# A change to a kernel

A Trainium2 kernel in raw Bass. Each change is traced through the code before it is run; then its result is given, and at the end why.

## The inputs

From the reference program:

~~~python
kernel_name = 'mk_prb_d1_jaxref_r8_8b0793'
~~~

The reference program's inputs, by name, type and shape:

~~~text
L0_attn_x: float32 [8, 512, 128]
L0_attn_Wq_down: float32 [128, 1024]
L0_attn_Wk_down: float32 [128, 1024]
L0_attn_Wv_down: float32 [128, 1024]
L0_attn_Wq_up_c: float32 [64, 4]
L0_attn_Wq_up_e: float32 [64, 4]
L0_attn_Wk_up_c: float32 [64, 4]
L0_attn_Wk_up_e: float32 [64, 4]
L0_attn_Wv_up: float32 [64, 8]
L0_attn_Wc: float32 [128, 128]
L0_ffn_Wqkv: float32 [6, 128, 3072]
L0_ffn_q_scale: float32 [6, 64]
L0_ffn_k_scale: float32 [6, 64]
L0_ffn_Wo: float32 [6, 1024, 128]
L0_ffn_ln_g: float32 [6, 128]
L0_ffn_ln_b: float32 [6, 128]
L0_ffn_W1: float32 [6, 128, 682]
L0_ffn_b1: float32 [6, 682]
L0_ffn_W2: float32 [6, 341, 128]
L0_ffn_b2: float32 [6, 128]
~~~

## The kernel

This version passes the check below. Parts that the changes do not touch are left out, as marked.

~~~python
import math
from contextlib import ExitStack
import numpy as np
import concourse.bass as bass
from concourse import mybir
F32, F32R, BF16 = mybir.dt.float32, mybir.dt.float32r, mybir.dt.bfloat16
ACT = mybir.ActivationFunctionType
ALU = mybir.AluOpType
AX = mybir.AxisListType
P = 128
B, T, C = 8, 512, 128
TT = T // P
NTOK = B * T
HEADS, DA, LAT = 16, 8, 64
DEPTH, D, WIN = 6, 64, 32
HP = HEADS // 2
INNER = HEADS * D
FF = 341
FCH = [(0, 128), (128, 128), (256, FF - 256)]
MASKED = -1.0e30
# ... lines 21 to 23 left out
def shape_constants():
# ... lines 25 to 50 left out
    row, key = np.arange(P), np.arange(2 * WIN)
# ... lines 52 to 54 left out
    lmask = np.stack([np.tile(np.where(np.concatenate([m, ok], 1), 0.0, MASKED), (1, HP // 2)) for m in (first, ok)], 1)
    tri = np.where(np.arange(P)[None] <= np.arange(P)[:, None], 0.0, MASKED)
    bf = mybir.dt.np(BF16)
# ... lines 58 to 64 stand in the diff
    ctx = ExitStack()
    with ctx:
        def sb(name, shape, dt=F32):
            return ctx.enter_context(nc.sbuf_tensor("sb_" + name, [P] + shape, dt))
        def sem(name):
# ... lines 70 to 76 stand in the diff
        xT = sb("xT", [NTOK])
        ident = sb("ident", [P])
# ... lines 79 to 85 stand in the diff
        wo_bd = sb("wo_bd", [HP, 2, C])
        wvo = sb("wvo", [HEADS, C])
        w1_hi, w1_lo = sb("w1_hi", [2 * FF], F32R), sb("w1_lo", [2 * FF], F32R)
        w2_hi, w2_lo = sb("w2_hi", [3, C], F32R), sb("w2_lo", [3, C], F32R)
# ... lines 90 to 93 left out
        qks = sb("qks", [2, 2, D])
        xs = sb("xs", [WIN + T])
        xwin = sb("xwin", [TT, 2, 4, P], F32R)
# ... lines 97 to 101 left out
        at = [0]
        def take(*shape):
            n = int(np.prod(shape))
            v = area[:, at[0]:at[0] + n]
            at[0] += n
            if len(shape) == 1:
                return v
            names = " ".join("abcde"[:len(shape)])
            return v.rearrange(f"p ({names}) -> p {names}", **dict(zip("abcde", shape)))
# ... lines 111 to 118 left out
        at[0] = 0
# ... lines 120 to 123 left out
        ld, lrs = take(B, T), take(B, T)
        at[0] = at_ln
        gg = take(2, 3, 512)
        uu = take(2, 3, 512)
# ... lines 128 to 143 stand in the diff
        xtok = area[:, 0:NTOK].rearrange("p (n c) -> p n c", c=C)
        lx = xn_all.rearrange("p (b t) -> p b t", t=T)
        final = area[:, AREA - 2 * NTOK:AREA].rearrange("p (s b t c) -> p s b t c", s=2, b=B, t=TT)
        lnm, lnv, lnr = sb("lnm", [NTOK // P]), sb("lnv", [NTOK // P]), sb("lnr", [NTOK // P])
        mlp = p2[:, :, :, :, :].rearrange("p a b c d -> p (a b c d)").rearrange("p (s e t) -> p s e t", s=2, e=2)
# ... lines 149 to 158 stand in the diff
        chunks += [ptT[:, i // 2, 4 * (i % 2):4 * (i % 2) + 4, :].rearrange("p a b -> p (a b)") for i in range(4)]
        uu_hi = [chunks[0:3], chunks[3:6]]
        uu_lo = [chunks[6:9], chunks[9:12]]
        spare = sb("spare", [28])
        banks = ctx.enter_context(nc.psum_tensor("bank", [P, 8, 512], F32))
        ps = [banks[:, i, :] for i in range(8)]
        pj, rbank, sbank, tbank, ybank, mbank = ps[0:2], ps[2], ps[3], ps[4], ps[5:7], ps[7]
        S = {n: sem(n) for n in (
# ... lines 167 to 175 stand in the diff
            "xwt", "xwev", "oo", "xupd",
            "lx", "lx_zero", "lmean", "ldif", "lsq", "lvar", "lln", "lrs", "lmul", "xn", "mhi", "mlo", "gate", "gelu", "aa",
# ... lines 178 to 189 left out
        def behind(t, i, part, lag):
            s = t - lag
# ... lines 192 to 212 stand in the diff
        @block.sync
        def _(sp):
# ... lines 215 to 224 stand in the diff
                sp.dma_start(dst, ins[name]).then_inc(S["c_weights"], 16)
            sp.dma_start(wc, ins["Wc"]).then_inc(S["c_weights"], 16)
            sp.dma_start(crot, ins["c_crot"]).then_inc(S["c_weights"], 16)
# ... lines 228 to 276 stand in the diff
                sp.wait_ge(S["wvo_mm"], l * 4)
                sp.dma_start(wqk_raw, ins["Wqkv"][source][:, 0:2 * INNER]).then_inc(S["w_loaded"], 16)
                sp.dma_start(wv_raw, ins["WvT"][source]).then_inc(S["w_loaded"], 16)
                sp.dma_start(wo_bd[0:64, :, 0, :], ins["Wo"][source][0]).then_inc(S["w_loaded"], 16)
                sp.dma_start(wo_bd[64:128, :, 1, :], ins["Wo"][source][1]).then_inc(S["w_loaded"], 16)
# ... lines 282 to 290 stand in the diff
                for j, (f0, fn) in enumerate(FCH):
                    sp.dma_start(b1[0:fn, j:j + 1], ins["b1"][l][f0:f0 + fn, :]).then_inc(S["w_loaded2"], 16)
                    sp.dma_start(b1[0:fn, 3 + j:4 + j], ins["b1"][l][FF + f0:FF + f0 + fn, :]).then_inc(S["w_loaded2"], 16)
                sp.wait_ge(S["xupd"], (l + 1) * (2 * B))
                sp.dma_start(w1, ins["W1"][l]).then_inc(S["w1_loaded"], 16)
                for j, (f0, fn) in enumerate(FCH):
                    sp.dma_start(w2[0:fn, j, :], ins["W2"][l][f0:f0 + fn, :]).then_inc(S["w2_loaded"], 16)
# ... lines 298 to 303 left out
        def _(pe):
            def mm(o, a, b, start=True, stop=True):
                return nc.tensor.matmul(o, a, b, start=start, stop=stop, skip_group_check=True)
            def split3(o, a_hi, a_lo, b_hi, b_lo):
# ... lines 308 to 314 stand in the diff
                    for i, (up, n) in enumerate(((upq, 16), (upk, 16), (upv, 8))):
                        for hp in range(HP):
                            m = mm(ps[4 + i][:, hp * 2 * n:(hp + 1) * 2 * n], wd[:, i, hp, :],
# ... lines 318 to 327 left out
            def bank_m(*op):
                need(pe, "m_free", m_at[op])
                return ps[7]
            def project_causal(a, i):
                mm(bank_m("rope", a, i), wcomb[:, i, :], xT[:, a * T:(a + 1) * T]).then_inc(S["c_proj"], 1)
            def causal_values(a):
                o = bank_m("v", a)
                for t in range(TT):
                    m = mm(o[:, t * P:(t + 1) * P], xT[:, a * T + t * P:a * T + (t + 1) * P], wcomb[:, 4, :])
                m.then_inc(S["v_mm"], 1)
            def turn_max(n):
# ... lines 339 to 448 stand in the diff
                    if b >= 4:
                        pe.wait_ge(S["ldif"], l * B + b - 3)
                    mm(ps[b % 4][:, :], avg[:, :], lx[:, b, :]).then_inc(S["lmean"], 1)
                def variance(b):
# ... lines 453 to 455 left out
                    mm(ps[4 + b % 4][:, :], avg[:, :], lx[:, b, :]).then_inc(S["lvar"], 1)
                pe.wait_ge(S["gelu"], l * (3 * B))
                def step(t, i, part):
# ... lines 459 to 528 left out
                    def weigh(lag, wp):
                        if not (v := behind(t, i, part, lag)):
                            return
                        tt, bt = v
                        m_ = g_of(bt) * 8 + 2 * tt + wp
                        pe.wait_ge(S["ptev"], m_ + 1)
                        pe.wait_ge(S["xwev"], g_of(bt) * 4 + tt + 1)
                        pe.wait_ge(S["yev0"], m_)
                        pe.wait_ge(S["yev1"], m_)
                        for part_ in range(2):
                            cols = slice(256 * part_, 256 * part_ + 256)
                            for w2_ in range(2):
                                keys = slice(64 * w2_, 64 * w2_ + 64)
                                m = mm(ybank[w2_][:, cols], xw[keys, tt, wp, :], pT[keys, wp, cols])
                                if part_:
                                    m.then_inc(S["yy"], 1)
# ... lines 545 to 633 left out
            for b in range(B):
                pe.wait_ge(S["mx"], (layers - 1) * B + (b + 1 if b < 6 else B))
                for t in range(TT):
                    c0 = b * T + t * P
# ... lines 638 to 640 left out
        def _(act):
            def copy(o, i):
                return nc.scalar.activation(o, i, ACT.Copy)
            nc.scalar.preload_act_table_set("natural_log_exp_and_others")
            act.wait_ge(S["eps_set"], 1)
            def turned_tokens(b):
                act.wait_ge(S["xn_tr"], b + 1)
                copy(xT[:, b * T:(b + 1) * T], ps[b % 4][:, :]).then_inc(S["xT_ready"], 1)
            for q in range(4):
# ... lines 650 to 655 left out
                tiles = slice(8 * q, 8 * q + 8)
# ... lines 657 to 660 left out
                nc.scalar.activation(lnr[:, tiles], lnr[:, tiles], ACT.Exp, scale=-0.5).then_inc(S["ln0_rstd"], 1)
# ... lines 662 to 673 left out
            copy(wcomb[:, 4, :].rearrange("p (r g d) -> p g r d", r=4, g=4),
# ... lines 675 to 723 stand in the diff
                def heads_of_tokens(tt, bt):
                    g = (l * B + bt) * 4 + tt
                    act.wait_ge(S["xs_part"], g + 1)
                    c0 = WIN + tt * P
                    copy(xs_hi[:, tt, :], xs[:, c0:c0 + P]).then_inc(S["xs_high"], 1)
# ... lines 729 to 884 left out
        def _(dve):
            tt_, ts_ = nc.vector.tensor_tensor, nc.vector.tensor_scalar
# ... lines 887 to 903 left out
            for q in range(4):
                tiles = slice(8 * q, 8 * q + 8)
                dve.wait_ge(S[f"xload{q}"], 16)
                nc.vector.tensor_reduce(lnm[:, tiles], xtok[:, tiles, :], AX.X, ALU.add).then_inc(S["ln0_mean"], 1)
                dve.wait_ge(S["ln0_mean"], 2 * q + 1)
                ts_(lnm[:, tiles], lnm[:, tiles], -1.0 / C, None, ALU.mult).then_inc(S["ln0_mean"], 1)
                if q:
                    normalise_tokens(q - 1)
# ... lines 912 to 918 stand in the diff
                i = 2 * side + stage
                if stage == 0:
                    dve.wait_ge(S["c_proj"], a * 4 + i + 1)
                    need(dve, "c_split", a * 4 + 2 * side)
                    tt_(ra, ps[7], crot[:, 2 * side, :], ALU.mult).then_inc(S["m_free"], 1)
                elif stage == 1:
                    dve.wait_ge(S["c_proj"], a * 4 + i + 1)
                    tt_(rb_, ps[7], crot[:, 2 * side + 1, :], ALU.mult).then_inc(S["m_free"], 1)
                elif stage == 2:
# ... lines 928 to 934 stand in the diff
                else:
                    dve.wait_ge(S["c_split"], a * 4 + 2 * side + 1)
# ... lines 937 to 979 stand in the diff
                for c in range(4):
                    w = slice(c * 512, (c + 1) * 512)
                    dve.wait_ge(S["w_split_h"], 4 * l + c + 1)
                    tt_(wqk_lo[:, w], wqk_raw[:, w], wqk_hi[:, w].bitcast(F32), ALU.subtract).then_inc(S["w_split"], 2)
# ... lines 984 to 989 left out
            with dve.Fori(0, layers) as l:
                def deviation(b):
                    dve.wait_ge(S["lmean"], l * B + b + 1)
                    dve.wait_ge(S["lx"], l * B + b + 1)
                    tt_(ld[:, b, :], lx[:, b, :], ps[b % 4][:, :], ALU.subtract).then_inc(S["ldif"], 1)
                def shift_tokens(b):
                    nc.vector.tensor_copy(lx[0:64, b, :], xT[0:64, b * T:(b + 1) * T])
                    nc.vector.tensor_copy(lx[64:128, b, 1:T], xT[64:128, b * T:(b + 1) * T - 1]).then_inc(S["lx"], 1)
                def load_tile(tt, bt, again):
# ... lines 999 to 1002 left out
                    c0, base = WIN + tt * P, bt * T + tt * P
# ... lines 1004 to 1007 left out
                def rests_of_tile(tt, bt):
                    g = (l * B + bt) * 4 + tt
                    c0 = WIN + tt * P
# ... lines 1011 to 1013 left out
                def step(t, i, part):
# ... lines 1015 to 1072 left out
                    def update():
# ... lines 1074 to 1079 left out
                        dst = xT[:, bass.ds(bt * T + hf * 256, 256)]
# ... lines 1081 to 1146 left out
                def add_result(n, batch, e):
                    dve.wait_ge(S["down"], n + 1)
                    dst = xT[:, bass.ds(batch * T, T)]
# ... lines 1150 to 1168 left out
            for b in range(B):
                dve.wait_ge(S["f_tr"], b + 1)
                tt_(final[:, 1, b, :, :], ps[b][:, :].rearrange("p (t c) -> p t c", t=TT), final[:, 0, b, :, :], ALU.add)\
                    .then_inc(S["f_sum"], 1)
# ... lines 1173 to 1183 stand in the diff
            nc.gpsimd.memset(kT[:, :, 0:WIN], 0.0).then_inc(S["kT_zero"], 1)
# ... lines 1185 to 1237 left out
def kernel(L0_attn_x, L0_attn_Wq_down, L0_attn_Wk_down, L0_attn_Wv_down, L0_attn_Wq_up_c, L0_attn_Wq_up_e,
# ... lines 1239 to 1245 left out
    def two_heads(parts):
        n = sum(p.shape[1] for p in parts)
        o = np.zeros((P, 2, n), f32)
        o[0:LAT, 0], o[LAT:P, 1] = np.concatenate(parts, 1), np.concatenate(parts, 1)
        return o
    swap4, zero4 = [1, 0, 3, 2], np.zeros((LAT, 4), f32)
    qc, qe, kc, ke, vu = (np.asarray(a) for a in (L0_attn_Wq_up_c, L0_attn_Wq_up_e, L0_attn_Wk_up_c, L0_attn_Wk_up_e,
                                                  L0_attn_Wv_up))
    W, W1, W2 = np.asarray(L0_ffn_Wqkv), np.asarray(L0_ffn_W1), np.asarray(L0_ffn_W2)
    Wo = np.asarray(L0_ffn_Wo).reshape(DEPTH, HP, 2, D, C).transpose(0, 2, 3, 1, 4)
    WvT = W[:, :, 2 * INNER:].transpose(0, 2, 1).reshape(DEPTH, HP, P, C).transpose(0, 2, 1, 3)
# ... lines 1257 to 1266 stand in the diff
    }
    arrays = {k: np.ascontiguousarray(v) for k, v in arrays.items()}
    nc = bacc.Bacc("TRN2", target_bir_lowering=False, num_devices=1)
    ins = {k: nc.dram_tensor("in_" + k, v.shape, mybir.dt.from_np(v.dtype), kind="ExternalInput").ap()
# ... lines 1271 to 1275 left out
~~~

## The check

Each version is built for the chip and then run in the instruction-level simulator with its race detector on. The run must end, and the outputs must be finite and agree with the reference within bounds. A version can fail by a data race, a semaphore race, a deadlock, NaN or inf, wrong values, a read of memory that it has not written, or a refusal by the build. The simulator fills memory that was never written with NaN and refuses most reads of bytes that still belong to an earlier tile.

## Change 1, to the kernel above

~~~diff
--- before.py
+++ after.py
@@ -58,7 +58,10 @@
     return {
         "c_rot": rot, "c_crot": crot, "c_lmask": lmask.astype(bf), "c_tri": tri.astype(bf),
         "c_id": np.eye(P, dtype=f32), "c_idb": np.eye(P, dtype=f32).astype(bf),
-        "c_rows": np.stack([np.zeros(P), np.where(np.arange(P) % DA < 2, 1.0, 0.0)], 1).astype(f32),
+        "c_rows": np.stack([np.zeros(P), (np.arange(P) % DA < 2) * (np.arange(P) // DA % 2 == 0),
+                            np.arange(P) // 32 % 2 == 0, np.arange(P) // 32 % 2 == 1], 1).astype(f32),
+        "c_swap": np.stack([np.roll(np.eye(P, dtype=f32), P // 2, 0), np.roll(tri, P // 2, 0)], 1).astype(bf),
+        "c_perm": (np.arange(P)[:, None] == 16 * (np.arange(P) // 16) + DA + np.arange(P) % DA).astype(f32),
         "c_avg": np.full((P, P), 1.0 / C, f32),
     }
 def build(nc, ins, out, layers=DEPTH):
@@ -70,7 +73,7 @@
             return ctx.enter_context(nc.semaphore("s_" + name))
         scratch = nc.dram_tensor("x_plus_causal", [B, TT, P, C], F32, kind="Internal").ap()
         xd = ins["x"].rearrange("b (t p) c -> b p t c", p=P)
-        qk_rows = nc.dram_tensor("qk_rows", [2, P, 4, T], F32R, kind="Internal").ap().bitcast(F32)
+        qk_rows = nc.dram_tensor("qk_rows", [2, 2, P, 4, T], F32R, kind="Internal").ap().bitcast(F32)
         mx_rows = nc.dram_tensor("max_rows", [2, 2, 16, P], F32R, kind="Internal").ap().bitcast(F32)
         scr = scratch.rearrange("b t p c -> b p t c")
         od = out.rearrange("b (t p) c -> b p t c", p=P)
@@ -79,7 +82,7 @@
         identb = sb("identb", [P], BF16)
         lmask = sb("lmask", [2, HP * 2 * WIN], BF16)
         tri = sb("tri", [P], BF16)
-        krows = sb("krows", [2])
+        krows = sb("krows", [4])
         avg = sb("avg", [P])
         eps, guard = sb("eps", [1]), sb("guard", [2])
         wqk_hi, wqk_lo = sb("wqk_hi", [2 * INNER], F32R), sb("wqk_lo", [2 * INNER], F32R)
@@ -128,16 +131,17 @@
         assert at[0] <= AREA - 4096 - HP * (WIN + T)
         at[0] = 0
         et0, et1, et2 = take(4, T), take(4, T - P), take(4, T - P)
-        v32 = take(2, TT * 4, 4 * (32 + DA))
+        v32 = take(2, TT * 4 * 2, 2, 32)
         crot = take(4, T)
         ra, rb_ = take(T), take(T)
-        ysum, yraw, yT = take(T), take(T), take(T)
+        ysum, yraw, yT = take(T), take(T), take(2, T)
         xb = take(T)
         wcomb = take(5, P)
         upq, upk, upv = take(2, 16), take(2, 16), take(2, 8)
-        wc = take(C)
+        wc, perm = take(2, C), take(P)
         nmx = take(2, 32)
-        ones32 = take(4, 32)
+        swapped_halves = take(2, P // 2).bitcast(BF16)
+        identb2, tri2 = swapped_halves[:, 0, :], swapped_halves[:, 1, :]
         xres = take(2, TT, C)
         wd = take(3, HP, P)
         assert at[0] <= AREA
@@ -149,10 +153,9 @@
         mlp_hi, mlp_lo = mlp[:, 0], mlp[:, 1]
         split_qk = mlp
         stacks = xwin[:, :, :, :, :].rearrange("p a b c d -> p (a b c d)").rearrange("p (s g t) -> p s g t", s=2, g=4)
-        stack_q = [xwin[:, 0:2, :, :, :].rearrange("p a b c d -> p (a b c d)").rearrange("p (g t) -> p g t", g=4),
-                   wqk_hi[:, :].rearrange("p (g t) -> p g t", g=4)]
-        stack_k = [xwin[:, 2:4, :, :, :].rearrange("p a b c d -> p (a b c d)").rearrange("p (g t) -> p g t", g=4),
-                   wqk_lo[:, :].rearrange("p (g t) -> p g t", g=4)]
+        qm = xwin[:, :, :, :, :].rearrange("p a b c d -> p (a b c d)").rearrange("p (n x t) -> p n x t", n=4, x=2)
+        stack_q = wqk_hi[:, :].rearrange("p (g t) -> p g t", g=4)
+        stack_k = wqk_lo[:, :].rearrange("p (g t) -> p g t", g=4)
         mrows = ptT[:, :, 0:2, :]
         xs_hi, xs_lo = xwin[:, :, 0, 0, :], xwin[:, :, 1, 0, :]
         chunks = [stacks[:, i // 4, i % 4, :] for i in range(8)]
@@ -167,9 +170,10 @@
             "const", "xload0", "xload1", "xload2", "xload3", "c_weights", "eps_set", "wo_zero", "w_loaded", "w_loaded2", "w1_loaded", "w2_loaded",
             "wcomb_mm", "wcomb_ready",
             "ln0_mean", "ln0_sq", "ln0_rstd", "ln0_x", "xn_tr", "xT_ready", "xs_zero",
-            "rows_set", "rows_out", "qk_out", "mx_out", "v32_zero", "nmx_zero", "ones_set", "c_proj", "c_rope", "c_split", "stack0", "stack1", "stack2", "stack3", "v_mm",
+            "rows_set", "rows_out0", "rows_out1", "qk_out", "mx_out", "v32_zero", "v32_set", "nmx_zero", "c_proj", "c_rope", "c_split",
+            "stack_q0", "stack_q1", "stack_q2", "stack_q3", "stack_k0", "stack_k1", "stack_k2", "stack_k3", "qm_ready", "v_mm", "v_half",
             "m_free", "c_s1", "c_max", "c_mt", "c_mh", "mrow0", "mrow1", "mrow2", "mrow3",
-            "c_s2", "c_exp", "c_pv", "c_lns", "c_inv", "c_yraw", "yT_ready", "ca_mm", "res_in", "ca_out",
+            "c_s2", "c_exp", "c_pv", "c_perm", "c_inv", "c_yraw", "yT_ready", "ca_mm", "res_in", "ca_out",
             "kT_zero", "w_split", "w_split_h", "w_split_a", "rots_ready", "wvo_mm", "wvo_ready", "xs_part", "xs_high", "xs_ready",
             "proj", "sq", "rotd", "ssq", "ssq_raw", "guard_set", "ln_part", "rn", "add", "qn", "tr", "ev", "score",
             "smax", "sub", "exp", "ssum", "srec", "pn", "pt", "ptev", "yy", "yev0", "yev1",
@@ -192,21 +196,22 @@
             if (part == 0 and s < 0) or (part == 2 and s >= 2 * TT):
                 return None
             return s % TT, i + s // TT
-        FULL = 2 * 16
         SLOTS = B * 4
-        m_order = []
-        for it in range(-2, B):
-            for hg in range(4):
-                if 0 <= 4 * it + 3 + hg < SLOTS:
-                    m_order.append(("max", 4 * it + 3 + hg))
-                if hg < 2 and it + 2 < B:
-                    m_order += [("rope", it + 2, 2 * hg), ("rope", it + 2, 2 * hg + 1)]
-                if hg == 2 and it >= 1:
-                    m_order.append(("out", it - 1))
-                if hg == 2 and 0 <= it + 1 < B:
-                    m_order.append(("v", it + 1))
-        m_order.append(("out", B - 1))
-        m_at = {op: n for n, op in enumerate(m_order)}
+        FIRST, LAST = -7, 4 * (B - 1) + 9
+        def valid(a):
+            return 0 <= a < B
+        def slot(n):
+            return 0 <= n < SLOTS
+        m_at = {}
+        for s in range(FIRST, LAST + 1):
+            for name, there in ((("max", s - 1), slot(s - 1)),
+                                ((("v", s // 4), ("out", (s - 9) // 4), ("rope", (s + 6) // 4, 1), ("rope", (s + 5) // 4, 2))[s % 4],
+                                 valid((s // 4, (s - 9) // 4, (s + 6) // 4, (s + 5) // 4)[s % 4])),
+                                ((("perm", (s - 4) // 4, 0), ("rope", (s + 7) // 4, 0), ("perm", (s - 6) // 4, 1),
+                                  ("rope", (s + 5) // 4, 3))[s % 4],
+                                 valid(((s - 4) // 4, (s + 7) // 4, (s - 6) // 4, (s + 5) // 4)[s % 4]))):
+                if there:
+                    m_at[name] = len(m_at)
         def need(eng, name, v):
             if not isinstance(v, int) or v > 0:
                 eng.wait_ge(S[name], v)
@@ -215,10 +220,11 @@
             tokens = ins["x"].rearrange("b (t p) c -> p (b t) c", p=P)
             for q in range(4):
                 sp.dma_start(xtok[:, 8 * q:8 * q + 8, :], tokens[:, 8 * q:8 * q + 8, :]).then_inc(S[f"xload{q}"], 16)
-            for dst, name in ((ident, "c_id"), (identb, "c_idb"), (tri, "c_tri"), (krows, "c_rows"), (avg, "c_avg")):
+            for dst, name in ((ident, "c_id"), (identb, "c_idb"), (tri, "c_tri"), (krows, "c_rows"), (perm, "c_perm"), (avg, "c_avg")):
                 sp.dma_start(dst[:, :], ins[name]).then_inc(S["const"], 16)
             sp.dma_start(lmask[:, :, :], ins["c_lmask"]).then_inc(S["const"], 16)
             sp.dma_start(rot[:, :, :, :], ins["c_rot"]).then_inc(S["const"], 16)
+            sp.dma_start(swapped_halves, ins["c_swap"]).then_inc(S["const"], 16)
             for i, name in enumerate(("wqdT", "wkdT", "wvdT")):
                 sp.dma_start(wd[:, i, :, :], ins[name]).then_inc(S["c_weights"], 16)
             for dst, name in ((upq, "upq"), (upk, "upk"), (upv, "upv")):
@@ -228,49 +234,48 @@
             sp.dma_start(xres[:, 0, :, :], xd[0]).then_inc(S["res_in"], 16)
             for side in range(2):
                 sp.wait_ge(S["rows_set"], side + 1)
-                sp.dma_start(qk_rows[side, :, 3, :], split_qk[:, side, 0, :].bitcast(F32)).then_inc(S["rows_out"], 16)
+                for buffer in range(2):
+                    sp.dma_start(qk_rows[buffer, side, :, 3, :], split_qk[:, side, 0, :].bitcast(F32)).then_inc(S[f"rows_out{side}"], 16)
             def split_out(a):
                 sp.wait_ge(S["c_split"], 4 * a + 4)
-                sp.wait_ge(S["rows_out"], 2 * 16)
-                for hg in range(4):
-                    need(sp, f"stack{hg}", FULL * a)
                 for term in range(3):
-                    sp.dma_start(qk_rows[0, :, term, :], split_qk[:, 0, term // 2, :].bitcast(F32)).then_inc(S["qk_out"], 16)
-                    sp.dma_start(qk_rows[1, :, term, :], split_qk[:, 1, term % 2, :].bitcast(F32)).then_inc(S["qk_out"], 16)
-            def stack(a, hg):
+                    sp.dma_start(qk_rows[a % 2, 0, :, term, :], split_qk[:, 0, term // 2, :].bitcast(F32)).then_inc(S["qk_out"], 16)
+                    sp.dma_start(qk_rows[a % 2, 1, :, term, :], split_qk[:, 1, term % 2, :].bitcast(F32)).then_inc(S["qk_out"], 16)
+            def stack(n, side, stk, name):
+                a, hg = n // 4, n % 4
+                sp.wait_ge(S["rows_out0"], 2 * 16)
+                sp.wait_ge(S["rows_out1"], 2 * 16)
                 sp.wait_ge(S["qk_out"], 6 * 16 * (a + 1))
-                if a >= 2:
-                    sp.wait_ge(S["c_s2"], 12 * (4 * (a - 2) + hg + 1))
-                for side, stk in enumerate((stack_q[a % 2], stack_k[a % 2])):
-                    sp.dma_start(stk[:, hg, :].bitcast(F32), qk_rows[side, 32 * hg:32 * hg + 32, :, :].rearrange("h e t -> (h e) t"))                        .then_inc(S[f"stack{hg}"], 16)
+                sp.dma_start(stk[:, hg, :].bitcast(F32),
+                             qk_rows[a % 2, side, 32 * hg:32 * hg + 32, :, :].rearrange("h e t -> (h e) t")).then_inc(S[f"{name}{hg}"], 16)
             def max_rows(n):
-                a, hg = n // 4, n % 4
                 sp.wait_ge(S["m_free"], m_at["max", n] + 1)
                 sp.dma_start(mx_rows[n % 2].rearrange("e q t -> q e t"), mrows[0:16, n % 2, :, :].bitcast(F32)).then_inc(S["mx_out"], 16)
                 sp.wait_ge(S["mx_out"], 16 * (n + 1))
                 for part in range(2):
-                    sp.dma_start(stack_q[a % 2][3 + 4 * part:P:32, hg, :].bitcast(F32),
-                                 mx_rows[n % 2, part].rearrange("(r q) t -> r (q t)", r=4)).then_inc(S[f"mrow{hg}"], 16)
-            for it in range(-2, B):
-                for hg in range(4):
-                    if 0 <= 4 * it + 3 + hg < SLOTS:
-                        max_rows(4 * it + 3 + hg)
-                    if hg == 0 and 0 <= it + 1 < B:
-                        stack(it + 1, 3)
-                    if hg == 2 and it + 2 < B:
-                        split_out(it + 2)
-                        stack(it + 2, 0)
-                        stack(it + 2, 1)
-                    if hg == 3 and it + 2 < B:
-                        stack(it + 2, 2)
-                    if hg == 3 and it >= 1:
-                        sp.wait_ge(S["m_free"], m_at["out", it - 1] + 1)
-                        sp.dma_start(scr[it - 1], xres[:, 1, :, :]).then_inc(S["ca_out"], 16)
-                        sp.wait_ge(S["ca_out"], it * 16)
-                        sp.dma_start(xres[:, 0, :, :], xd[it]).then_inc(S["res_in"], 16)
+                    sp.dma_start(qm[3 + 4 * part:P:64, n % 4, :, :].rearrange("p x t -> p (x t)").bitcast(F32),
+                                 mx_rows[n % 2, part].rearrange("(g q) t -> g (q t)", g=2)).then_inc(S[f"mrow{n % 4}"], 16)
+            for s in range(FIRST, LAST + 1):
+                if slot(s - 1):
+                    max_rows(s - 1)
+                if slot(s + 1):
+                    need(sp, "c_s2", 12 * (s - 2))
+                    stack(s + 1, 1, stack_k, "stack_k")
+                if s % 4 == 0 and valid(s // 4 + 1):
+                    split_out(s // 4 + 1)
+                if slot(s + 2):
+                    need(sp, "qm_ready", 2 * (s - 1))
+                    stack(s + 2, 0, stack_q, "stack_q")
+                if s % 4 == 1 and valid((s - 9) // 4):
+                    a = (s - 9) // 4
+                    sp.wait_ge(S["m_free"], m_at["out", a] + 1)
+                    sp.dma_start(scr[a], xres[:, 1, :, :]).then_inc(S["ca_out"], 16)
+                    if valid(a + 1):
+                        sp.wait_ge(S["ca_out"], (a + 1) * 16)
+                        sp.dma_start(xres[:, 0, :, :], xd[a + 1]).then_inc(S["res_in"], 16)
             for l in range(layers + 1):
                 source = min(l, layers - 1)
-                sp.wait_ge(S["c_pv"], 3 * SLOTS)
+                sp.wait_ge(S["c_pv"], 12 * SLOTS)
                 sp.wait_ge(S["wo_zero"], 1)
                 sp.wait_ge(S["xupd"], l * (2 * B))
                 sp.wait_ge(S["w_split"], l * 8)
@@ -282,9 +287,6 @@
                 sp.dma_start(qks[:, :, :, :], ins["qks"][source].unsqueeze(0).to_broadcast([P, 2, 2, D])).then_inc(S["w_loaded"], 16)
                 if l == layers:
                     break
-                if l == 0:
-                    sp.wait_ge(S["m_free"], len(m_order))
-                    sp.dma_start(scr[B - 1], xres[:, 1, :, :]).then_inc(S["ca_out"], 16)
                 sp.wait_ge(S["mx"], l * B)
                 for j, name in enumerate(("ln_g", "ln_b", "b2")):
                     sp.dma_start(lng[:, j:j + 1], ins[name][l]).then_inc(S["w_loaded2"], 16)
@@ -308,7 +310,7 @@
                 mm(o, a_hi, b_hi, True, False)
                 mm(o, a_hi, b_lo, False, False)
                 return mm(o, a_lo, b_hi, False, True)
-            pe.wait_ge(S["const"], 7 * 16)
+            pe.wait_ge(S["const"], 9 * 16)
             for b in range(B):
                 if b == 4:
                     pe.wait_ge(S["c_weights"], 8 * 16)
@@ -339,110 +341,108 @@
                 o = bank_m("max", n)
                 pe.wait_ge(S["c_max"], 8 * n + 8)
                 nc.tensor.transpose(o[0:32, 0:P], nmx[:, n % 2, :], ident[:, :]).then_inc(S["c_mt"], 1)
+            def move_sums(a, j):
+                o = bank_m("perm", a, j)
+                pe.wait_ge(S["c_yraw"], 2 * a + j + 1)
+                mm(o, perm, yraw).then_inc(S["c_perm"], 1)
             def causal_out(a):
                 o = bank_m("out", a)
-                pe.wait_ge(S["yT_ready"], a + 1)
+                pe.wait_ge(S["yT_ready"], 2 * a + 2)
                 for t in range(TT):
-                    m = mm(o[:, t * P:(t + 1) * P], yT[:, t * P:(t + 1) * P], wc)
+                    mm(o[:, t * P:(t + 1) * P], yT[:, 0, t * P:(t + 1) * P], wc[:, 0, :], True, False)
+                    m = mm(o[:, t * P:(t + 1) * P], yT[:, 1, t * P:(t + 1) * P], wc[:, 1, :], False, True)
                 m.then_inc(S["ca_mm"], 1)
             def rows_of_scores(n, u):
-                a, hg, qt = n // 4, n % 4, u % 4
+                hg, x, qt = n % 4, u // 4, u % 4
                 need(pe, "c_max", 8 * n + u)
                 if u == 0:
-                    pe.wait_ge(S[f"stack{hg}"], FULL * (a + 1))
-                keys = (qt + 1) * P
-                for x in range(2):
-                    r = 2 * (u // 4) + x
-                    rows = slice(32 * r, 32 * r + 32)
-                    mm(ps[x][:, 0:keys], stack_q[a % 2][rows, hg, qt * P:(qt + 1) * P], stack_k[a % 2][rows, hg, 0:keys],
-                       True, False)
-                for x in range(2):
-                    m = mm(ps[x][:, qt * P:keys], identb[:, :], tri[:, :], False, True)
-                m.then_inc(S["c_s1"], 1)
-            def columns_of_scores(n, j):
-                a, hg, r = n // 4, n % 4, j % 4
-                need(pe, "c_exp", 12 * n + j - 2)
-                if j == 0:
-                    pe.wait_ge(S[f"mrow{hg}"], 2 * 16 * (a + 1))
-                rows = slice(32 * r, 32 * r + 32)
-                o, k, q = ps[2 + j % 3], stack_k[a % 2][rows, hg, :], stack_q[a % 2][rows, hg, :]
-                for kt, c0 in (((0, 0),), ((1, 0),), ((2, 0), (3, 2 * P)))[j // 4]:
-                    mm(o[:, c0:c0 + T - kt * P], k[:, kt * P:(kt + 1) * P], q[:, kt * P:T], c0 == 0, False)
-                for c0 in (0, 2 * P)[0:1 + j // 8]:
-                    m = mm(o[:, c0:c0 + P], tri[:, :], identb[:, :], False, True)
-                m.then_inc(S["c_s2"], 1)
-            def weigh_values(n, kt, o, weights, last):
+                    pe.wait_ge(S["qm_ready"], 2 * n + 2)
+                    pe.wait_ge(S[f"stack_k{hg}"], 16 * (n // 4 + 1))
+                keys, queries = (qt + 1) * P, slice(qt * P, (qt + 1) * P)
+                low, high = slice(0, 64), slice(64, P)
+                for g, rows in ((0, low), (1, high)):
+                    mm(ps[g][:, 0:keys], qm[rows, n % 4, x, queries], stack_k[rows, hg, 0:keys], True, False)
+                for g, rows in ((0, low), (1, high)):
+                    mm(ps[g][:, queries], identb[rows, :], tri[rows, :], False, False)
+                for g, rows in ((0, low), (1, high)):
+                    mm(ps[g][:, queries], identb2[rows, :], tri2[rows, :], False, True).then_inc(S["c_s1"], 1)
+            def columns_of_scores(n, p):
+                hg, T_, x = n % 4, p // 2, p % 2
+                need(pe, "c_exp", 12 * n + 2 * p - 2)
+                if p == 0:
+                    pe.wait_ge(S[f"mrow{hg}"], 2 * 16 * (n // 4 + 1))
+                b0 = ps[2 + 2 * p % 4], ps[3 + 2 * p % 4]
+                low, high = slice(0, 64), slice(64, P)
+                blocks = (((0, 0),), ((1, 0),), ((2, 0), (3, 2 * P)))[T_]
+                for kt, c0 in blocks:
+                    for g, rows in ((0, low), (1, high)):
+                        mm(b0[g][:, c0:c0 + T - kt * P], stack_k[rows, hg, kt * P:(kt + 1) * P], qm[rows, n % 4, x, kt * P:T], c0 == 0, False)
+                for kt, c0 in blocks:
+                    for g, rows in ((0, low), (1, high)):
+                        mm(b0[g][:, c0:c0 + P], tri[rows, :], identb[rows, :], False, False)
+                    for g, rows in ((0, low), (1, high)):
+                        m = mm(b0[g][:, c0:c0 + P], tri2[rows, :], identb2[rows, :], False, True)
+                        if kt == blocks[-1][0]:
+                            m.then_inc(S["c_s2"], 1)
+            def weigh_causal(n, kt):
                 a, hg = n // 4, n % 4
+                pe.wait_ge(S["c_exp"], 12 * n + (4, 8, 12, 12)[kt])
+                if kt == 0 and hg % 2 == 0:
+                    pe.wait_ge(S["m_free"], m_at["v", a] + 1)
+                    need(pe, "c_yraw", 2 * a + hg // 2)
                 e, c0 = ((et0, 0), (et1, 0), (et2, 0), (et2, 2 * P))[kt]
                 for r in range(4):
-                    m = mm(o[32 * r:32 * r + 32, kt * P:T], weights(kt, r), e[:, r, c0:c0 + T - kt * P],
-                           hg == 0 and kt == 0, hg == 3 and kt == 3)
-                if last:
-                    m.then_inc(S["c_pv"], 1)
-            def weigh_causal(n, kt, last=False):
-                a, hg = n // 4, n % 4
-                pe.wait_ge(S["c_exp"], 12 * n + (4, 8, 12, 12)[kt])
-                if kt == 0 and hg == 0:
-                    pe.wait_ge(S["m_free"], m_at["v", a] + 1)
-                    need(pe, "c_yraw", a)
-                weigh_values(n, kt, ps[5], lambda kt, r: v32[:, a % 2, 4 * kt + r, 32 * hg:32 * hg + 32], False)
-            def sum_causal(n, kt, last):
-                a, hg = n // 4, n % 4
-                if kt == 0 and hg == 0:
-                    pe.wait_ge(S["ones_set"], 5)
-                    need(pe, "c_lns", a)
-                weigh_values(n, kt, ps[6], lambda kt, r: ones32[:, hg, :], last)
-            def end_of_slot(n):
-                for kt in (2, 3):
-                    weigh_causal(n, kt)
-                    sum_causal(n, kt, kt == 3)
-            for it in range(-2, B):
-                for hg in range(4):
-                    n2, n1 = 4 * it + hg, 4 * it + 4 + hg
-                    def tiles(*js):
-                        if n2 >= 0:
-                            for j in js:
-                                columns_of_scores(n2, j)
-                    def unit(u):
-                        if 0 <= n1 < SLOTS:
-                            rows_of_scores(n1, u)
-                    tiles(0, 1, 2)
-                    if n2 >= 1:
-                        end_of_slot(n2 - 1)
-                    if 0 <= n1 - 1 < SLOTS:
-                        turn_max(n1 - 1)
-                    unit(0)
-                    tiles(3)
-                    unit(1)
-                    tiles(4, 5)
-                    if hg < 2 and it + 2 < B:
-                        project_causal(it + 2, 2 * hg)
-                    if hg == 2 and it >= 1:
-                        causal_out(it - 1)
-                    unit(2)
-                    if n2 >= 0:
-                        weigh_causal(n2, 0)
-                    tiles(6)
-                    unit(3)
-                    if n2 >= 0:
-                        sum_causal(n2, 0, True)
-                    tiles(7, 8)
-                    if hg < 2 and it + 2 < B:
-                        project_causal(it + 2, 2 * hg + 1)
-                    if hg == 2 and 0 <= it + 1 < B:
-                        causal_values(it + 1)
-                    unit(4)
-                    if n2 >= 0:
-                        weigh_causal(n2, 1)
-                        sum_causal(n2, 1, True)
-                    tiles(9)
-                    unit(5)
-                    tiles(10)
-                    unit(6)
-                    tiles(11)
-                    unit(7)
-            end_of_slot(SLOTS - 1)
-            causal_out(B - 1)
+                    m = mm(ps[6][32 * r:32 * r + 32, kt * P:T], v32[:, a % 2, (kt * 4 + r) * 2 + hg // 2, hg % 2, :],
+                           e[:, r, c0:c0 + T - kt * P], hg % 2 == 0 and kt == 0, hg % 2 == 1 and kt == 3)
+                    if kt != 2:
+                        m.then_inc(S["c_pv"], 1)
+            for s in range(FIRST, LAST + 1):
+                n1, n2, k = s, s - 2, s % 4
+                def unit(u):
+                    if slot(n1):
+                        rows_of_scores(n1, u)
+                def pair(p):
+                    if slot(n2):
+                        columns_of_scores(n2, p)
+                def weigh(n, kt):
+                    if slot(n):
+                        weigh_causal(n, kt)
+                pair(0)
+                if slot(n1 - 1):
+                    turn_max(n1 - 1)
+                unit(0)
+                weigh(n2 - 1, 2)
+                weigh(n2 - 1, 3)
+                pair(1)
+                unit(1)
+                if k == 0 and valid(s // 4):
+                    causal_values(s // 4)
+                if k == 1 and valid((s - 9) // 4):
+                    causal_out((s - 9) // 4)
+                if k == 2 and valid((s + 6) // 4):
+                    project_causal((s + 6) // 4, 1)
+                if k == 3 and valid((s + 5) // 4):
+                    project_causal((s + 5) // 4, 2)
+                pair(2)
+                unit(2)
+                weigh(n2, 0)
+                unit(3)
+                pair(3)
+                if k == 0 and valid((s - 4) // 4):
+                    move_sums((s - 4) // 4, 0)
+                if k == 1 and valid((s + 7) // 4):
+                    project_causal((s + 7) // 4, 0)
+                if k == 2 and valid((s - 6) // 4):
+                    move_sums((s - 6) // 4, 1)
+                if k == 3 and valid((s + 5) // 4):
+                    project_causal((s + 5) // 4, 3)
+                unit(4)
+                pair(4)
+                unit(5)
+                weigh(n2, 1)
+                pair(5)
+                unit(6)
+                unit(7)
             with pe.Fori(0, layers) as l:
                 def mean(b):
                     pe.wait_ge(S["lx"], l * B + b + 1)
@@ -675,49 +675,62 @@
                  ps[6][:, 0:128].rearrange("p (g r d) -> p g r d", g=4, r=4)).then_inc(S["wcomb_ready"], 1)
             for side in range(2):
                 copy(split_qk[:, side, 0, :], krows[:, side:side + 1].to_broadcast([P, T])).then_inc(S["rows_set"], 1)
-            def exp_columns(n, j):
-                T_, r = j // 4, j % 4
-                act.wait_ge(S["c_s2"], 12 * n + j + 1)
-                need(act, "c_pv", 3 * (n - 1) + T_ + 1)
+            def exp_pair(n, p):
+                if not slot(n):
+                    return
+                T_, x = p // 2, p % 2
                 w = T if T_ == 0 else T - P
-                nc.scalar.activation((et0, et1, et2)[T_][:, r, :], ps[2 + j % 3][:, 0:w], ACT.Exp).then_inc(S["c_exp"], 1)
+                need(act, "c_pv", 12 * (n - 1) + 4 * T_ + 4)
+                for g in range(2):
+                    act.wait_ge(S["c_s2"], 12 * n + 2 * p + g + 1)
+                    nc.scalar.activation((et0, et1, et2)[T_][:, 2 * g + x, :], ps[2 + (2 * p + g) % 4][:, 0:w], ACT.Exp)                        .then_inc(S["c_exp"], 1)
             def heads_of_max(n):
                 act.wait_ge(S["c_mt"], n + 1)
                 if n >= 2:
                     act.wait_ge(S["mx_out"], 16 * (n - 1))
                 copy(mrows[0:32, n % 2, 0, :], ps[7][0:32, 0:P]).then_inc(S["c_mh"], 1)
-            def weighed_causal(a):
-                act.wait_ge(S["c_pv"], 12 * a + 12)
-                need(act, "yT_ready", a)
-                copy(yraw, ps[5][:, :]).then_inc(S["c_yraw"], 1)
-                nc.scalar.activation(ysum, ps[6][:, :], ACT.Ln).then_inc(S["c_lns"], 1)
-                act.wait_ge(S["c_lns"], a + 1)
+            def weighed_causal(a, j):
+                act.wait_ge(S["c_pv"], 12 * (4 * a + 2 * j + 2))
+                need(act, "yT_ready", 2 * a + j)
+                copy(yraw, ps[6][:, :]).then_inc(S["c_yraw"], 1)
+            def sums_inverted(a, j):
+                act.wait_ge(S["c_perm"], 2 * a + j + 1)
+                need(act, "yT_ready", 2 * a + j)
+                nc.scalar.activation(ysum, ps[7][:, :], ACT.Ln).then_inc(S["m_free"], 1)
+                act.wait_ge(S["m_free"], m_at["perm", a, j] + 1)
                 nc.scalar.activation(ysum, ysum, ACT.Exp, scale=-1.0).then_inc(S["c_inv"], 1)
             def values_out(a):
                 act.wait_ge(S["v_mm"], a + 1)
-                act.wait_ge(S["v32_zero"], 1)
-                need(act, "c_pv", 12 * (a - 1))
-                copy(v32[:, a % 2, :, :].rearrange("p k (g x) -> p k g x", x=32 + DA)[:, :, :, 0:DA],
-                     ps[7].rearrange("p (k g d) -> p k g d", g=4, d=DA)).then_inc(S["m_free"], 1)
-            for it in range(-2, B):
-                for hg in range(4):
-                    n2, n1 = 4 * it + hg, 4 * it + 4 + hg
-                    for j in range(12):
-                        if n2 >= 0:
-                            exp_columns(n2, j)
-                        if j == 1 and 0 <= n1 - 1 < SLOTS:
-                            heads_of_max(n1 - 1)
-                        if j == 2 and hg == 0 and it >= 1:
-                            weighed_causal(it - 1)
-                        if j == 8 and hg == 2 and 0 <= it + 1 < B:
-                            values_out(it + 1)
-            weighed_causal(B - 1)
+                act.wait_ge(S["v32_set"], 2)
+                need(act, "c_pv", 48 * (a - 1))
+                cols = ps[7].rearrange("p (m i d) -> p m i d", i=2, d=DA)
+                copy(v32[:, a % 2, :, 0, 0:DA], cols[:, :, 0, :]).then_inc(S["v_half"], 1)
+                act.wait_ge(S["v_half"], a + 1)
+                copy(v32[:, a % 2, :, 1, 2 * DA:3 * DA], cols[:, :, 1, :]).then_inc(S["m_free"], 1)
+            for s in range(FIRST, LAST + 1):
+                n1, n2 = s, s - 2
+                a, j = (s - 4) // 4, s % 4 // 2
+                half_done = s % 2 == 0 and valid(a)
+                exp_pair(n2, 0)
+                if slot(n1 - 1):
+                    heads_of_max(n1 - 1)
+                exp_pair(n2, 1)
+                if half_done:
+                    weighed_causal(a, j)
+                exp_pair(n2, 2)
+                if s % 4 == 0 and valid(s // 4):
+                    values_out(s // 4)
+                exp_pair(n2, 3)
+                exp_pair(n2, 4)
+                if half_done:
+                    sums_inverted(a, j)
+                exp_pair(n2, 5)
             def heads_of_weights(l):
                 act.wait_ge(S["w_loaded"], (l + 1) * (5 * 16))
                 for c in range(4):
                     w = slice(c * 512, (c + 1) * 512)
                     copy(wqk_hi[:, w], wqk_raw[:, w]).then_inc(S["w_split_h"], 1)
-            act.wait_ge(S["c_pv"], 3 * SLOTS)
+            act.wait_ge(S["c_pv"], 12 * SLOTS)
             heads_of_weights(0)
             act.wait_ge(S["guard_set"], 1)
             with act.Fori(0, layers) as l:
@@ -912,7 +925,7 @@
             normalise_tokens(3)
             dve.wait_ge(S["xT_ready"], B)
             dve.wait_ge(S["c_weights"], 8 * 16)
-            dve.wait_ge(S["const"], 7 * 16)
+            dve.wait_ge(S["const"], 9 * 16)
             nc.vector.memset(nmx.rearrange("p a b -> p (a b)"), 0.0).then_inc(S["nmx_zero"], 1)
             dve.wait_ge(S["nmx_zero"], 1)
             def rope(a, side, stage):
@@ -928,7 +941,7 @@
                     dve.wait_ge(S["m_free"], m_at["rope", a, 2 * side + 1] + 1)
                     tt_(ra, ra, rb_, ALU.add).then_inc(S["c_rope"], 1)
                 elif stage == 3:
-                    dve.wait_ge(S["rows_out"], 2 * 16)
+                    dve.wait_ge(S[f"rows_out{side}"], 2 * 16)
                     need(dve, "qk_out", 6 * 16 * a)
                     dve.wait_ge(S["c_rope"], 2 * a + side + 1)
                     nc.vector.tensor_copy(split_qk[:, side, 0, :], ra).then_inc(S["c_split"], 1)
@@ -937,43 +950,75 @@
                     tt_(split_qk[:, side, 1, :], ra, split_qk[:, side, 0, :].bitcast(F32), ALU.subtract)\
                         .then_inc(S["c_split"], 1)
             def maxima(n, u):
-                r, qt = 2 * (u // 4), u % 4
-                dve.wait_ge(S["c_s1"], 8 * n + u + 1)
+                x, qt = u // 4, u % 4
+                dve.wait_ge(S["c_s1"], 16 * n + 2 * u + 2)
                 if u == 0 and n >= 2:
                     dve.wait_ge(S["c_mt"], n - 1)
-                nc.vector.tensor_reduce(nmx[:, n % 2, 0:16].rearrange("p (r t) -> p r t", t=TT)[:, r:r + 2, qt],
+                nc.vector.tensor_reduce(nmx[:, n % 2, 0:16].rearrange("p (g x t) -> p g x t", g=2, t=TT)[:, :, x, qt],
                                         banks[:, 0:2, 0:(qt + 1) * P], AX.X, ALU.max, negate=True).then_inc(S["c_max"], 1)
             def rests_of_max(n):
                 dve.wait_ge(S["c_mh"], n + 1)
                 tt_(mrows[0:32, n % 2, 1, :], ps[7][0:32, 0:P], mrows[0:32, n % 2, 0, :].bitcast(F32), ALU.subtract)\
                     .then_inc(S["m_free"], 1)
-            def divided(a):
-                dve.wait_ge(S["c_inv"], a + 1)
-                dve.wait_ge(S["c_yraw"], a + 1)
+            def divided(a, j):
+                dve.wait_ge(S["c_inv"], 2 * a + j + 1)
+                dve.wait_ge(S["c_yraw"], 2 * a + j + 1)
                 need(dve, "ca_mm", a)
-                tt_(yT, yraw, ysum, ALU.mult).then_inc(S["yT_ready"], 1)
+                tt_(yT[:, j, :], yraw, ysum, ALU.mult).then_inc(S["yT_ready"], 1)
             def causal_sum(a):
                 dve.wait_ge(S["ca_mm"], a + 1)
                 dve.wait_ge(S["res_in"], (a + 1) * 16)
                 tt_(xres[:, 1, :, :], ps[7].rearrange("p (t c) -> p t c", t=TT), xres[:, 0, :, :], ALU.add)\
                     .then_inc(S["m_free"], 1)
-            for it in range(-2, B):
-                for hg in range(4):
-                    n1 = 4 * it + 4 + hg
-                    for u in range(8):
-                        if 0 <= n1 < SLOTS:
-                            maxima(n1, u)
-                        if u == 0 and 0 <= n1 - 1 < SLOTS:
-                            rests_of_max(n1 - 1)
-                        if hg < 2 and it + 2 < B and u in (2, 4, 5, 6, 7):
-                            rope(it + 2, hg, (2, 4, 5, 6, 7).index(u))
-                        if u == 4 and hg == 1 and it >= 1:
-                            divided(it - 1)
-                        if u == 3 and hg == 2 and it >= 1:
-                            causal_sum(it - 1)
-            divided(B - 1)
-            causal_sum(B - 1)
-            dve.wait_ge(S["m_free"], len(m_order))
+            for s in range(FIRST, LAST + 1):
+                n1, k = s, s % 4
+                q_batch, k_batch = (s + 7) // 4, (s + 5) // 4
+                def maximum(u):
+                    if slot(n1):
+                        maxima(n1, u)
+                def turn_q(stage):
+                    if valid(q_batch):
+                        rope(q_batch, 0, stage)
+                def turn_k(stage):
+                    if valid(k_batch):
+                        rope(k_batch, 1, stage)
+                maximum(0)
+                if slot(n1 - 1):
+                    rests_of_max(n1 - 1)
+                maximum(1)
+                if k == 1 and valid((s - 5) // 4):
+                    divided((s - 5) // 4, 0)
+                if k == 3 and valid((s - 7) // 4):
+                    divided((s - 7) // 4, 1)
+                maximum(2)
+                if k == 1 and valid((s - 9) // 4):
+                    causal_sum((s - 9) // 4)
+                if k == 2:
+                    turn_q(1)
+                if k == 3:
+                    turn_k(0)
+                maximum(3)
+                if k == 2:
+                    turn_q(2)
+                maximum(4)
+                if k == 1:
+                    turn_q(0)
+                if k == 3:
+                    turn_k(1)
+                maximum(5)
+                if k == 2:
+                    turn_q(3)
+                if k == 3:
+                    turn_k(2)
+                maximum(6)
+                if k == 2:
+                    turn_q(4)
+                if k == 3:
+                    turn_k(3)
+                maximum(7)
+                if k == 3:
+                    turn_k(4)
+            dve.wait_ge(S["m_free"], len(m_at))
             nc.vector.memset(xs[:, 0:WIN + 1], 0.0).then_inc(S["xs_zero"], 1)
             def prepare_weights(l):
                 dve.wait_ge(S["w_loaded"], (l + 1) * (5 * 16))
@@ -1173,11 +1218,17 @@
         @block.gpsimd
         def _(pool):
             pt_ = nc.gpsimd.tensor_tensor
-            nc.gpsimd.memset(v32.rearrange("p a b c -> p (a b c)"), 0.0).then_inc(S["v32_zero"], 1)
-            nc.gpsimd.memset(ones32.rearrange("p a b -> p (a b)"), 0.0).then_inc(S["ones_set"], 1)
-            pool.wait_ge(S["ones_set"], 1)
-            for hg in range(4):
-                nc.gpsimd.memset(ones32[:, hg, DA * hg:DA * hg + DA], 1.0).then_inc(S["ones_set"], 1)
+            nc.gpsimd.memset(v32.rearrange("p a b c d -> p (a b c d)"), 0.0).then_inc(S["v32_zero"], 1)
+            pool.wait_ge(S["v32_zero"], 1)
+            for i in range(2):
+                nc.gpsimd.memset(v32[:, :, :, i, 16 * i + DA:16 * i + 2 * DA], 1.0).then_inc(S["v32_set"], 1)
+            pool.wait_ge(S["const"], 9 * 16)
+            for n in range(SLOTS):
+                pool.wait_ge(S[f"stack_q{n % 4}"], 16 * (n // 4 + 1))
+                need(pool, "c_s2", 12 * (n - 3))
+                for x in range(2):
+                    nc.gpsimd.tensor_tensor(qm[:, n % 4, x, :], stack_q[:, n % 4, :].bitcast(F32),
+                                            krows[:, 2 + x:3 + x].to_broadcast([P, T]), ALU.mult).then_inc(S["qm_ready"], 1)
             pool.wait_ge(S["ca_out"], B * 16)
             pool.wait_ge(S["wcomb_ready"], 5)
             nc.gpsimd.memset(qbd.rearrange("p a b c d e -> p (a b c d e)"), 0.0)
@@ -1257,10 +1308,13 @@
     qs, ks = np.asarray(L0_ffn_q_scale), np.asarray(L0_ffn_k_scale)
     half = D // 2
     qks = np.stack([np.stack([s, s], 1) for s in (qs, ks)], 1)
+    wc = np.zeros((4, 2, 2 * DA, 2, C), f32)
+    wc[:, :, 0:DA] = np.asarray(L0_attn_Wc).reshape(2, 2, 4, DA, C).transpose(2, 1, 3, 0, 4)
+    wc = wc.reshape(P, 2, C)
     arrays = {
         "x": L0_attn_x, "wqdT": turned(L0_attn_Wq_down), "wkdT": turned(L0_attn_Wk_down), "wvdT": turned(L0_attn_Wv_down),
         "upq": two_heads([qc, qe, zero4, qe[:, swap4]]), "upk": two_heads([kc, ke, zero4, ke[:, swap4]]),
-        "upv": two_heads([vu]), "Wc": np.asarray(L0_attn_Wc).reshape(4, 4, DA, C).transpose(1, 0, 2, 3).reshape(P, C), "Wqkv": W, "WvT": WvT, "Wo": Wo, "qks": qks,
+        "upv": two_heads([vu]), "Wc": wc, "Wqkv": W, "WvT": WvT, "Wo": Wo, "qks": qks,
         "ln_g": np.asarray(L0_ffn_ln_g)[:, :, None], "ln_b": np.asarray(L0_ffn_ln_b)[:, :, None],
         "b2": np.asarray(L0_ffn_b2)[:, :, None], "W1": W1, "b1": np.asarray(L0_ffn_b1)[:, :, None], "W2": W2,
         **shape_constants(),
~~~

### Trace

1. Hunks in order.
   - Constants: `c_rows` grows to [P,4]; `c_swap` [P,2,P] bf16 and `c_perm` [P,P] are new.
   - DRAM `qk_rows` gains a leading buffer axis of 2; `krows` grows to [4].
   - Area: `v32` becomes (2,32,2,32), `yT` (2,T), `wc` (2,C); `perm` and `swapped_halves` are new; `ones32` goes.
   - Views: `qm` covers all of xwin as (4 slots, 2, 512); `stack_q` is wqk_hi and `stack_k` is wqk_lo, four slots each.
   - Semaphores: `rows_out0/1`, `stack_q*`, `stack_k*`, `qm_ready`, `v_half`, `v32_set`, `c_perm`.
   - `m_at` is rebuilt over s = -7..37 (bank 7).
   - SP, PE, ACT and DVE loops are re-timed by s. Pool builds `qm`. Host `Wc` is laid out anew.

2. Space. Old area total: 5120 + 5120 + 2048 + 1024 + 1536 + 512 + 640 + 80 + 128 + 64 + 128 + 1024 + 3072 = 20496 words. New: 5120 + 4096 + 2048 + 1024 + 2048 + 512 + 640 + 80 + 384 + 64 + 128 + 1024 + 3072 = 20240. The `assert at[0] <= AREA` holds more easily. xtok is words 0..4095 and the early writes into v32, crot, perm and swapped_halves start at 5120, so they miss it.

3. Constants. DMAs on `const`: ident, identb, tri, krows, perm, avg, lmask, rot, c_swap = 9, and PE, DVE and Pool wait `9 * 16`. Does ACT read krows unordered? It has waited `xn_tr`, which PE raises after its const wait. `c_weights` stays at 3+3+1+1 = 8. `take(2, P // 2).bitcast(BF16)` gives [P,2,128], which is the shape of c_swap.

4. Masking with half arrays. Rows 0..63 of identb and tri add tri[m,:] for m<64. identb2 holds eye[k+64] at k<64, so its low half adds m≥64. The high half is symmetric: identb gives m≥64, identb2 m<64. Each g therefore gets the full mask. Group g=0 uses row tile 0..63 and bank 0 (or 2, 4); g=1 uses rows 64..127 and bank 1 (or 3, 5). The Trainium skill (PSUM) says different row tiles must not write one bank at once; here each has its own bank.

5. Head selection. r = 2g+x. krows column 2 keeps p//32 even, column 3 odd, so `qm` x=0 holds heads 0 and 2, x=1 holds 1 and 3, with zeros elsewhere. The max is put on partitions 3, 7, 67, 71 for both x. Is the key row 1 there? Row 4h+3 of a stack is term 3 of dim h, and krows column 1 is 1 for dims 0 and 1 of even heads: rows 3, 7, 67, 71, and zero in odd heads. It closes. Before the max arrives those rows are zero, as krows column 0 is zero. Shapes: nmx order (g,x,t), 16 rows; `"(g q) t -> g (q t)"` gives [2,1024], equal to (x t) of `qm`.

6. Counts for one slot. `rows_of_scores` increments `c_s1` twice per unit, and maxima wait 16n+2u+2. `columns_of_scores` increments only in the last block, once per g: 2 per pair, 12 per n. `exp_pair` waits 12n+2p+g+1 on bank 2+(2p+g)%4; PE writes 2+(2p%4) and the next bank. Pair p reuses the banks of pair p-2, whose exps end at c_exp = 12n+2p-2, exactly the `need`. `c_pv`: kt 0, 1, 3 each add 4, so 12; ACT needs 12(n-1)+4T+4, which for T=2 covers kt 2 and 3. The global waits are now 12*SLOTS = 384. All agree.

7. Stack buffers. `stack_k(s+1)` replaces n=s-3; `c_s2 >= 12*(s-2)` means columns of s-3 are done. `stack_q(s+2)` replaces s-2; `qm_ready >= 2*(s-1)` means Pool read it. Pool's `qm` for n replaces n-4; `c_s2 >= 12*(n-3)`. The max DMA of n follows m_free of max n, which follows all rows of n, which waited `qm_ready 2n+2`, so the two writes of `qm` are ordered.

8. `split_out(a)` lost its stack waits. Can it overwrite `qk_rows[a%2]` while stacks of batch a-2 read it? It waits `c_split` 4a+4; DVE raises that in slot s=4a-5 after `maximum(7)` of n=4a-5, the last slot of batch a-2. PE waited `stack_k3` and `qm_ready` (so `stack_q3`) for that n. The reads are ordered. Likewise mx_rows[n%2]: `turn_max(n)` follows pair(0) of n-1 on PE, whose mrow wait, with that of n-2 a slot earlier, covers n-2.

9. Bank 7 order. For each s: max(s-1), then k=0 v, k=1 out, k=2 rope 1, k=3 rope 2; then perm 0, rope 0, perm 1, rope 3. PE issues in the same order: `turn_max`, the block before pair(2), the block after pair(3). First op is rope(0,0) at s=-7; at s=28 it is max 27, v 7, perm(6,0); last is out 7 at s=37=LAST. Total 32+8+8+32+16 = 96 = len(m_at). Releases on DVE and ACT follow it: k=1 rests, causal_sum, turn_q(0); k=0 rests, values_out, sums_inverted.

10. Deadlock search. For s=4a+5: DVE `divided(a,0)` waits `ca_mm` a, which PE's `causal_out(a-1)` in the same slot raises after unit(1); DVE has already done rests_of_max and maximum(1), so PE is free to issue it. ACT in slot 4a+4: weighed_causal needs c_pv of weigh(n2-1,3), issued before pair(1); PE's weigh(4a+2,0) then needs that c_yraw. perm waits m_free of v, released by ACT after pair 2, while PE issues perm after pair 3. Pair(5) needs exp pair 3, which ACT reaches before sums_inverted. SP: stack_k for n=4a at s=4a-1, stack_q at 4a-2, split_out at 4a-4, and c_split complete in DVE slot 4a-5. mrow of s-2 is sent in SP slot s-1, before PE's pair(0) of slot s. No cycle appears.

11. Values. wcomb's V columns are (r g d), so bank 7 reads as m = t*8+2r+g//2, i = g%2, as `weigh_causal` indexes `(kt * 4 + r) * 2 + hg // 2, hg % 2`. Row 16i+d holds the value and 16i+8+d the sum of ones. `perm` sends the sum to both halves, never zero, so Ln is finite. `wc` transposed to (r, i, d, hg//2, C) matches yT[:, j], and the sum rows meet zero weights. The v32 ones are written after `v32_zero`, and ACT waits `v32_set` 2. ps[6] starts fresh on kt=0 of even hg over all 512 columns of each quadrant; c_yraw 2a+hg//2 protects it.

12. Reuse of yraw, ysum and yT: `weighed_causal` and `sums_inverted` need yT_ready 2a+j, so the previous division (which follows c_inv and thus c_perm) is over; `divided` needs ca_mm a. v32[a%2] waits c_pv 48*(a-1), all of batch a-2.

13. The tail: the last scr store moved into the loop at s=37, with ca_out reaching B*16 for Pool. ACT's write to wqk_hi follows c_pv 384, after Pool's last `stack_q` read. Where wqk_raw lies relative to xres is left out; SP issues it later than m_free of the last out, so only the scr read of xres could be outstanding.

14. Operand legality: Pool's `tensor_tensor` reads and writes SBUF only, with fp32 inputs and an F32R output of values already split, times 0 or 1. Matmuls with 64 rows start at 0 or 64. Bank 7 is read by ACT and DVE only.

15. No fault was found. The riskiest new access is the overwrite of `qk_rows[a % 2]` without its old waits; `sp.wait_ge(S["c_split"], 4 * a + 4)` closes it through the maxima of slot 4a-5. Remaining doubt lies in omitted aliases of the area. The forecast is a pass.

Verdict before the run: it passes the check (chance of passing: 84 in 100).

### Result

The version passed the check. It also gave the right result on a Trainium2 chip.

## Why change 1 passed

A near version failed with a data race:

~~~text
PsumBankConflict: PSUM bank conflict (core 0): PE WRITE(bank) and the earlier PE WRITE(bank) both use PSUM bank 0, partitions 0-31, and nothing orders them: the earlier instruction is PE instruction #67 and engine PE is only synchronized with PE instructions through #63. PSUM collision: two Tensor Engine matmuls from different row tiles (stationary operands at SBUF partitions 0 and 64, tiling mode 64x128) write the same PSUM bank quadrant (partitions 0-127 and 0-127) without ordering. The PE array runs different row tiles of one tiling mode concurrently; on trn2 this is NRT error 1004 (PSUM_COLLISION) at 4 or more fp32 columns per matmul and silently wrong sums at 1-2 columns.
[cut]
~~~

From that version to this one (the hunks that bear on the fault; 2 others are left out):

~~~diff
--- before.py
+++ after.py
@@ -61,4 +61,5 @@
         "c_rows": np.stack([np.zeros(P), (np.arange(P) % DA < 2) * (np.arange(P) // DA % 2 == 0),
                             np.arange(P) // 32 % 2 == 0, np.arange(P) // 32 % 2 == 1], 1).astype(f32),
+        "c_swap": np.stack([np.roll(np.eye(P, dtype=f32), P // 2, 0), np.roll(tri, P // 2, 0)], 1).astype(bf),
         "c_perm": (np.arange(P)[:, None] == 16 * (np.arange(P) // 16) + DA + np.arange(P) % DA).astype(f32),
         "c_avg": np.full((P, P), 1.0 / C, f32),
@@ -140,4 +141,6 @@
         wc, perm = take(2, C), take(P)
         nmx = take(2, 32)
+        swapped_halves = take(2, P // 2).bitcast(BF16)
+        identb2, tri2 = swapped_halves[:, 0, :], swapped_halves[:, 1, :]
         xres = take(2, TT, C)
         wd = take(3, HP, P)
@@ -222,4 +225,5 @@
             sp.dma_start(lmask[:, :, :], ins["c_lmask"]).then_inc(S["const"], 16)
             sp.dma_start(rot[:, :, :, :], ins["c_rot"]).then_inc(S["const"], 16)
+            sp.dma_start(swapped_halves, ins["c_swap"]).then_inc(S["const"], 16)
             for i, name in enumerate(("wqdT", "wkdT", "wvdT")):
                 sp.dma_start(wd[:, i, :, :], ins[name]).then_inc(S["c_weights"], 16)
@@ -307,5 +311,5 @@
                 mm(o, a_hi, b_lo, False, False)
                 return mm(o, a_lo, b_hi, False, True)
-            pe.wait_ge(S["const"], 8 * 16)
+            pe.wait_ge(S["const"], 9 * 16)
             for b in range(B):
                 if b == 4:
@@ -361,6 +365,6 @@
                 for g, rows in ((0, low), (1, high)):
                     mm(ps[g][:, queries], identb[rows, :], tri[rows, :], False, False)
-                for g, rows in ((0, high), (1, low)):
-                    mm(ps[g][:, queries], identb[rows, :], tri[rows, :], False, True).then_inc(S["c_s1"], 1)
+                for g, rows in ((0, low), (1, high)):
+                    mm(ps[g][:, queries], identb2[rows, :], tri2[rows, :], False, True).then_inc(S["c_s1"], 1)
             def columns_of_scores(n, p):
                 hg, T_, x = n % 4, p // 2, p % 2
@@ -377,6 +381,6 @@
                     for g, rows in ((0, low), (1, high)):
                         mm(b0[g][:, c0:c0 + P], tri[rows, :], identb[rows, :], False, False)
-                    for g, rows in ((0, high), (1, low)):
-                        m = mm(b0[g][:, c0:c0 + P], tri[rows, :], identb[rows, :], False, True)
+                    for g, rows in ((0, low), (1, high)):
+                        m = mm(b0[g][:, c0:c0 + P], tri2[rows, :], identb2[rows, :], False, True)
                         if kt == blocks[-1][0]:
                             m.then_inc(S["c_s2"], 1)
~~~

The change splits PE work into two 64-row tiles, g=0 on partitions 0 to 63 and g=1 on 64 to 127. The mask needs a sum over all 128 rows, so each bank needs both halves of it. That is where it could break.

The near version fetched the second half from the opposite rows: `for g, rows in ((0, high), (1, low))` with `identb[rows, :], tri[rows, :]`. Bank 0 thus took writes from the tile at partition 0 and then the tile at 64, with no wait between. The message names this: bank 0, row tiles 0 and 64, mode 64x128, the earlier write being PE instruction #67 while PE is synchronized with its own instructions only through #63. The earlier write is likely one of the low-row matmuls of `rows_of_scores`.

This version keeps `((0, low), (1, high))` and changes the operands: `identb2[rows, :], tri2[rows, :]` hold the halves rolled by 64 rows. Low rows then supply indices 64 to 127, high rows 0 to 63, so the mask is complete and each bank sees one row tile. `columns_of_scores` is mended alike; that its older form would also collide is not run.

The rule comes from the message and the Trainium skill (PSUM): different row tiles may not write one bank × quadrant concurrently. The new constant is ordered by the wait of `9 * 16`.

The trace in hindsight. The forecast was right. Step 4 decided it: it worked out both rolled halves and noted that each row tile keeps its own bank, which is the rule the near version broke.

Recounted: area 20496 to 20240 words, nine `const` DMAs, 12 `c_s2` and 12 `c_pv` per slot, 384 in all, and 32+8+8+32+16 = 96 operations on bank 7.

Step 15 ranked the `qk_rows` reuse as riskiest; the near failure lay in the place that step 4 had closed.

Steps 2 and 13 rested partly on left-out area lines. For the checked runs the result settles the doubt about aliases in the area, including `wqk_raw` beside the last store from `xres`.

To carry over. When PE work is split into row tiles, list for every PSUM bank the start partitions of all operands that accumulate into it, mask matmuls included. If a second half of the contraction is needed in the same tiling mode and bank, check that its data lies on the same rows as the first, or that a wait or an explicit drain orders the two.
